# A change to a kernel

A Trainium2 kernel in Tile for eight cores. Each change is traced through the code before it is run; then its result is given, and at the end why.

## The inputs

From the reference program:

~~~python
kernel_name = 'mk_flamingo_gated_d1_seqx_r4_0173ec'
~~~

The reference program's inputs, by name, type and shape, before any split over the cores:

~~~text
x: bfloat16 [4, 512, 256]
ctx_1024: bfloat16 [4, 512, 256]
g_xattn: bfloat16 [1]
g_ffn: bfloat16 [1]
L0_xattn_Wq: bfloat16 [256, 256]
L0_xattn_bq: bfloat16 [256]
L0_xattn_Wk: bfloat16 [256, 256]
L0_xattn_bk: bfloat16 [256]
L0_xattn_Wv: bfloat16 [256, 256]
L0_xattn_bv: bfloat16 [256]
L0_xattn_Wo: bfloat16 [256, 256]
L0_xattn_bo: bfloat16 [256]
L0_ffn_w_router: bfloat16 [256, 8]
L0_ffn_fc1_w: bfloat16 [8, 256, 512]
L0_ffn_fc2_w: bfloat16 [8, 256, 256]
L0_ffn_gate_w: bfloat16 [256, 512]
L0_ffn_up_w: bfloat16 [256, 512]
L0_ffn_down_w: bfloat16 [512, 256]
~~~

## The kernel

This version passes the check below.

~~~python
from contextlib import ExitStack
from concourse import mybir
from concourse.masks import make_identity
import concourse.bass as bass
AF = mybir.ActivationFunctionType
ALU = mybir.AluOpType
AX = mybir.AxisListType
ET = mybir.EngineType
BF = mybir.dt.bfloat16
F32 = mybir.dt.float32
F32R = mybir.dt.float32r
SAFE = 280.0
def input_shard_spec():
    return {
        "x": (("core_a", "core_b"), "hbm", None),
        "ctx_1024": (("core_a", "core_b"), None, None),
    }
def kernel(tc, ins, outs):
    nc = tc.nc
    out = outs[0]
    with (
        tc.sbuf_pool(name="const", bufs=1) as cst,
        tc.sbuf_pool(name="work", bufs=2) as wk,
        tc.sbuf_pool(name="pp", bufs=8) as ppool,
        tc.psum_pool(name="ps_m", bufs=2) as ps_m,
        tc.psum_pool(name="ps_o", bufs=1) as ps_o,
        tc.psum_pool(name="ps_y", bufs=1) as ps_y,
        ExitStack() as late,
    ):
        early = ExitStack()
        ps_s = early.enter_context(tc.psum_pool(name="ps_s", bufs=2))
        x_sb = cst.tile([128, 2, 256], BF, name="x_sb")
        c_sb = cst.tile([128, 4, 256], BF, name="c_sb")
        w_sb = {n: cst.tile([128, 2, 256], BF, name=n) for n in ("Wk", "Wq", "Wv", "Wo")}
        def wload(eng, n):
            eng.dma_start(out=w_sb[n][:], in_=ins["L0_xattn_" + n][:, :].rearrange("(t p) d -> p t d", p=128))
        def wload_half(eng, n, t):
            eng.dma_start(out=w_sb[n][:, t, :], in_=ins["L0_xattn_" + n][t * 128:(t + 1) * 128, :])
        xv = ins["x"][0].rearrange("(t p) d -> t p d", p=128)
        cv = ins["ctx_1024"][0].rearrange("(t p) d -> p t d", p=128)
        rows = cst.tile([1, 4, 256], BF, name="rows")
        def row_load(i, n):
            nc.sync.dma_start(out=rows[:, i, :], in_=ins["L0_xattn_" + n][None, :])
        nc.sync.dma_start(out=x_sb[:, 0, :], in_=xv[0])
        wload_half(nc.scalar, "Wk", 0)
        nc.sync.dma_start(out=c_sb[:, 0:2, :], in_=cv[:, 0:2])
        wload_half(nc.scalar, "Wq", 0)
        nc.scalar.preload_act_table(AF.Exp)
        nc.sync.dma_start(out=c_sb[:, 2:4, :], in_=cv[:, 2:4])
        row_load(0, "bq")
        wload_half(nc.sync, "Wk", 1)
        wload_half(nc.sync, "Wq", 1)
        wload(nc.sync, "Wv")
        nc.sync.dma_start(out=x_sb[:, 1, :], in_=xv[1])
        row_load(1, "bv")
        row_load(2, "bo")
        grow = cst.tile([1, 2], BF, name="grow")
        nc.sync.dma_start(out=grow[:, 0:1], in_=ins["g_xattn"][None, :])
        nc.sync.dma_start(out=grow[:, 1:2], in_=ins["g_ffn"][None, :])
        wload(nc.sync, "Wo")
        wr = cst.tile([128, 2, 8], BF, name="wr")
        nc.sync.dma_start(out=wr[:], in_=ins["L0_ffn_w_router"][:, :].rearrange("(t p) e -> p t e", p=128))
        gate = cst.tile([128, 2, 512], BF, name="gate")
        up = cst.tile([128, 2, 512], BF, name="up")
        down = cst.tile([128, 4, 256], BF, name="down")
        fc1 = cst.tile([128, 8, 2, 512], BF, name="fc1")
        fc2 = cst.tile([128, 8, 2, 256], BF, name="fc2")
        nc.sync.dma_start(out=gate[:], in_=ins["L0_ffn_gate_w"][:, :].rearrange("(t p) e -> p t e", p=128))
        nc.sync.dma_start(out=up[:], in_=ins["L0_ffn_up_w"][:, :].rearrange("(t p) e -> p t e", p=128))
        nc.sync.dma_start(out=down[:], in_=ins["L0_ffn_down_w"][:, :].rearrange("(t p) e -> p t e", p=128))
        for e in range(0, 8, 2):
            nc.sync.dma_start(out=fc1[:, e:e + 2], in_=ins["L0_ffn_fc1_w"][e:e + 2].rearrange("e (t p) f -> p e t f", p=128))
            nc.sync.dma_start(out=fc2[:, e:e + 2], in_=ins["L0_ffn_fc2_w"][e:e + 2].rearrange("e (t p) f -> p e t f", p=128))
        warm = cst.tile([128, 512], BF, name="warm")
        nc.vector.memset(warm[:], 0.0)
        ident = cst.tile([128, 128], BF, name="ident")
        make_identity(nc, ident[:])
        mhalf = cst.tile([128, 1], F32, name="mhalf")
        nc.vector.memset(mhalf[:], -0.5)
        ones = cst.tile([1, 128], BF, name="ones")
        nc.vector.memset(ones[:], 1.0)
        c256 = cst.tile([128, 128], BF, name="c256")
        nc.vector.memset(c256[:], 1.0 / 256.0)
        vaug = cst.tile([128, 4, 16, 17], BF, name="vaug")
        nc.vector.memset(vaug[:, :, :, 16:17], 1.0)
        vaug2 = cst.tile([128, 4, 2, 2, 8, 17], BF, name="vaug2")
        pw = ps_s.tile([128, 512], F32, name="s")
        for _ in range(6):
            nc.tensor.matmul(pw[:], lhsT=warm[:, 0:128], rhs=warm[:], start=True, stop=True)
        hmask = cst.tile([128, 8], F32, name="hmask")
        nc.vector.tensor_reduce(out=hmask[:], in_=ident[:].rearrange("p (h s) -> p h s", s=16), axis=AX.X, op=ALU.add)
        hfull = cst.tile([128, 8, 128], BF, name="hfull")
        nc.gpsimd.tensor_copy(out=hfull[:], in_=hmask[:].unsqueeze(2).to_broadcast([128, 8, 128]))
        identf = cst.tile([128, 128], F32, name="identf")
        def ln_stats(src, tag):
            st = wk.tile([128, 6], F32, name="st" + tag)
            nc.vector.bn_stats(out=st[:], in_=src)
            return ln_rest(st, tag)
        def ln_rest(st, tag):
            mv = wk.tile([128, 2], F32, name="mv" + tag)
            nc.vector.bn_aggr(out=mv[:], in_=st[:])
            rs = wk.tile([128, 1], F32, name="rs" + tag)
            ve = wk.tile([128, 1], F32, name="ve" + tag)
            nc.vector.tensor_scalar(out=ve[:], in0=mv[:, 1:2], scalar1=1e-5, scalar2=None, op0=ALU.add)
            nc.gpsimd.tensor_tensor(out=rs[:], in0=ve[:], in1=mhalf[:], op=ALU.pow)
            return mv, rs
        def ln_apply(dst, src, mv, rs):
            nc.vector.tensor_scalar(out=dst, in0=src, scalar1=mv[:, 0:1], scalar2=rs[:], op0=ALU.subtract, op1=ALU.mult)
        def transpose_w(pool, tag, dst, src):
            pt = pool.tile([128, 2, 256], BF, name=tag)
            for ib in range(2):
                for ob in range(2):
                    nc.tensor.transpose(pt[:, ib, ob * 128:(ob + 1) * 128], src[:, ob, ib * 128:(ib + 1) * 128], ident[:])
            nc.vector.tensor_copy(out=dst[:], in_=pt[:])
        def transpose_half(pool, tag, dst, src, ob):
            pt = pool.tile([128, 2, 128], BF, name=tag)
            for ib in range(2):
                nc.tensor.transpose(pt[:, ib, :], src[:, ob, ib * 128:(ib + 1) * 128], ident[:])
            nc.vector.tensor_copy(out=dst[:, :, ob * 128:(ob + 1) * 128], in_=pt[:])
        xln = cst.tile([128, 2, 256], BF, name="xln")
        wkT, wqT, wvT = [cst.tile([128, 2, 256], BF, name=n) for n in ("wkT", "wqT", "wvT")]
        woT = cst.tile([128, 2, 256], F32R, name="woT")
        woTb = cst.tile([128, 2, 256], BF, name="woTb")
        ctxT = cst.tile([128, 2, 512], BF, name="ctxT")
        kT = cst.tile([128, 2, 512], BF, name="kT")
        qn = cst.tile([128, 2, 2, 128], BF, name="qn")
        qz = cst.tile([128, 2, 2, 8, 128], BF, name="qz")
        bqc = cst.tile([128, 2], F32, name="bqc")
        cn = cst.tile([128, 2, 2, 8, 16], F32, name="cn")
        def ctx_transpose(hf, pool, tag, copy):
            pt = pool.tile([128, 2, 256], BF, name=tag)
            for ib in range(2):
                for t in range(2):
                    nc.tensor.transpose(pt[:, ib, t * 128:(t + 1) * 128], c_sb[:, 2 * hf + t, ib * 128:(ib + 1) * 128], ident[:])
            copy(out=ctxT[:, :, hf * 256:(hf + 1) * 256], in_=pt[:])
        def xtrans(t, pool, tag):
            xT = wk.tile([128, 2, 128], BF, name="xT")
            pt = pool.tile([128, 2, 128], BF, name=tag)
            for ib in range(2):
                nc.tensor.transpose(pt[:, ib, :], xln[:, t, ib * 128:(ib + 1) * 128], ident[:])
            nc.vector.tensor_copy(out=xT[:], in_=pt[:])
            return xT
        def kproj(b, pool, tag):
            pk = pool.tile([128, 512], F32, name=tag)
            for hf in range(2):
                for ib in range(2):
                    ks = slice(hf * 256, (hf + 1) * 256)
                    nc.tensor.matmul(pk[:, ks], lhsT=wkT[:, ib, b * 128:(b + 1) * 128], rhs=ctxT[:, ib, ks], start=ib == 0, stop=ib == 1)
            return pk
        def qproj(t, b, xT, first=False):
            pq = ps_m.tile([128, 128], F32, name="m")
            for ib in range(2):
                nc.tensor.matmul(pq[:], lhsT=wqT[:, ib, b * 128:(b + 1) * 128], rhs=xT[:, ib, :], start=ib == 0, stop=ib == 1)
            if first:
                nc.vector.scalar_tensor_tensor(
                    out=qz[:, b, t, 0:2, :], in0=pq[:].unsqueeze(1).to_broadcast([128, 2, 128]), scalar=bqc[:, b:b + 1],
                    in1=hfull[:, 0:2, :], op0=ALU.add, op1=ALU.mult)
            nc.vector.tensor_scalar(out=qn[:, b, t, :], in0=pq[:], scalar1=bqc[:, b:b + 1], scalar2=None, op0=ALU.add)
        def qmask(t, b, h, n):
            nc.vector.tensor_tensor(
                out=qz[:, b, t, h:h + n, :], in0=qn[:, b, t:t + 1, :].to_broadcast([128, n, 128]),
                in1=hfull[:, h:h + n, :], op=ALU.mult)
        def vproj(k2):
            pv = ps_m.tile([128, 2, 256], F32, name="m")
            for kk in range(2):
                kb = 2 * k2 + kk
                for ib in range(2):
                    nc.tensor.matmul(pv[:, kk, :], lhsT=ctxT[:, ib, kb * 128:(kb + 1) * 128], rhs=wvT[:, ib, :], start=ib == 0, stop=ib == 1)
            nc.vector.tensor_copy(out=vaug[:, 2 * k2:2 * k2 + 2, :, 0:16], in_=pv[:].rearrange("p k (h s) -> p k h s", s=16))
        class Att:
            def __init__(self, t):
                self.t = t
                self.p = {}
            def scores(self, i):
                b, h = i // 4, (2 * i) % 8
                s = ps_s.tile([128, 4, 256], F32, name="s")
                for kb in range(4):
                    nc.tensor.matmul(
                        s[:, kb, :], lhsT=kT[:, b, kb * 128:(kb + 1) * 128],
                        rhs=qz[:, b, self.t, h:h + 2, :].rearrange("p h q -> p (h q)"), start=True, stop=True)
                p = ppool.tile([128, 4, 2, 128], BF, name="p")
                nc.scalar.activation(out=p[:].rearrange("p k h q -> p (k h q)"), in_=s[:].rearrange("p k q -> p (k q)"), func=AF.Exp, scale=0.25)
                self.p[i] = p
            def pv(self, i):
                if i == 0:
                    self.po = (ps_y if self.t else ps_o).tile([128, 16, 17], F32, name="y" if self.t else "po")
                p = self.p.pop(i)
                for hh in range(2):
                    h = 2 * i + hh
                    for kb in range(4):
                        nc.tensor.matmul(self.po[:, h, :], lhsT=p[:, kb, hh, :], rhs=vaug[:, kb, h, :], start=kb == 0, stop=kb == 3)
            def normalise(self):
                rc = wk.tile([128, 16], F32, name="rc")
                nc.vector.reciprocal(out=rc[:], in_=self.po[:, :, 16])
                nc.vector.tensor_tensor(
                    out=cn[:, :, self.t], in0=self.po[:, :, 0:16].rearrange("p (b h) s -> p b h s", b=2),
                    in1=rc[:].rearrange("p (b h) -> p b h", b=2).unsqueeze(3).to_broadcast([128, 2, 8, 16]), op=ALU.mult)
        def safe_attention():
            cnv = cn[:].rearrange("p b t h s -> p b (t h) s")
            qzv = qz[:].rearrange("p b t h q -> p b (t h) q")
            vv = vaug2[:].rearrange("p k b t h s -> p k b (t h) s")
            for t in range(2):
                nc.vector.tensor_copy(out=vaug2[:, :, :, t], in_=vaug[:].rearrange("p k (b h) s -> p k b h s", b=2))
            for b in range(2):
                with tc.For_i(0, 16) as i:
                    vh = wk.tile([128, 4, 17], BF, name="vh")
                    nc.vector.tensor_copy(out=vh[:], in_=vv[:, :, b, bass.ds(i, 1), :].rearrange("p k a s -> p k (a s)"))
                    s = ps_m.tile([128, 512], F32, name="m")
                    nc.tensor.matmul(s[:], lhsT=qzv[:, b, bass.ds(i, 1), :].rearrange("p a q -> p (a q)"), rhs=kT[:, b, :], start=True, stop=True)
                    nm = wk.tile([128, 1], F32, name="nm")
                    nc.vector.reduce_max(out=nm[:], in_=s[:], axis=AX.X)
                    nc.vector.tensor_scalar(out=nm[:], in0=nm[:], scalar1=-0.25, scalar2=None, op0=ALU.mult)
                    p = wk.tile([128, 512], BF, name="psafe")
                    nc.scalar.activation(out=p[:], in_=s[:], func=AF.Exp, scale=0.25, bias=nm[:])
                    ptp = ps_m.tile([128, 4, 128], BF, name="m")
                    for kb in range(4):
                        nc.tensor.transpose(ptp[:, kb, :], p[:, kb * 128:(kb + 1) * 128], ident[:])
                    pT = wk.tile([128, 4, 128], BF, name="psafeT")
                    nc.vector.tensor_copy(out=pT[:], in_=ptp[:])
                    po = ps_o.tile([128, 17], F32, name="po")
                    for kb in range(4):
                        nc.tensor.matmul(po[:], lhsT=pT[:, kb, :], rhs=vh[:, kb, :], start=kb == 0, stop=kb == 3)
                    rc = wk.tile([128, 1], F32, name="rcs")
                    nc.vector.reciprocal(out=rc[:], in_=po[:, 16:17])
                    nc.vector.tensor_scalar(out=cnv[:, b, bass.ds(i, 1), :].rearrange("p a s -> p (a s)"), in0=po[:, 0:16], scalar1=rc[:], scalar2=None, op0=ALU.mult)
        tg = cst.tile([128, 2], F32, name="tg")
        borow = cst.tile([1, 256], BF, name="borow")
        wrc = cst.tile([128, 2, 8], F32, name="wrc")
        class Post:
            def __init__(self, t):
                self.t = t
                self.x1 = wk.tile([128, 256], F32, name="x1")
                self.x2T = wk.tile([128, 2, 128], BF, name="x2T")
                self.x2s = wk.tile([128, 8, 2, 128], BF, name="x2s")
                self.se = wk.tile([128, 8], BF, name="se")
            def run(self, copy):
                t, x1, x2T = self.t, self.x1, self.x2T
                ptt = ps_m.tile([128, 2, 128], F32, name="m")
                for ib in range(2):
                    nc.tensor.transpose(ptt[:, ib, :], cn[:, ib, t].rearrange("p h s -> p (h s)"), identf[:])
                cT = wk.tile([128, 2, 128], F32R, name="cT")
                nc.vector.tensor_copy(out=cT[:], in_=ptt[:])
                px = ps_m.tile([128, 256], F32, name="m")
                nc.tensor.matmul(px[:], lhsT=ones[:], rhs=borow[:], start=True, stop=False)
                yield
                for ib in range(2):
                    nc.tensor.matmul(px[:], lhsT=cT[:, ib, :], rhs=woT[:, ib, :], start=False, stop=ib == 1)
                nc.vector.scalar_tensor_tensor(out=x1[:], in0=px[:], scalar=tg[:, 0:1], in1=x_sb[:, t, :], op0=ALU.mult, op1=ALU.add)
                mv, rs = ln_stats(x1[:], "b")
                yield
                p1 = ps_m.tile([128, 2, 128], F32, name="m")
                for ib in range(2):
                    nc.tensor.transpose(p1[:, ib, :], x1[:, ib * 128:(ib + 1) * 128], identf[:])
                x1T = wk.tile([128, 2, 128], F32, name="x1T")
                copy(out=x1T[:], in_=p1[:])
                x2 = wk.tile([128, 256], BF, name="x2")
                ln_apply(x2[:], x1[:], mv, rs)
                yield
                pl = ps_m.tile([128, 8], F32, name="m")
                for ib in range(2):
                    nc.tensor.matmul(pl[:], lhsT=x1T[:, ib, :], rhs=wrc[:, ib, :], start=ib == 0, stop=ib == 1)
                mx = wk.tile([128, 8], F32, name="mx")
                nc.vector.max(out=mx[:], in_=pl[:])
                df = wk.tile([128, 1], F32, name="df")
                nc.vector.tensor_scalar(out=df[:], in0=mx[:, 0:1], scalar1=mx[:, 1:2], scalar2=rs[:], op0=ALU.subtract, op1=ALU.mult)
                th = wk.tile([128, 1], F32, name="th")
                nc.scalar.activation(out=th[:], in_=df[:], func=AF.Tanh, scale=0.5)
                m1 = wk.tile([128, 8], F32, name="m1")
                nc.vector.tensor_scalar(out=m1[:], in0=pl[:], scalar1=mx[:, 0:1], scalar2=None, op0=ALU.is_ge)
                c2 = wk.tile([128, 8], F32, name="c2")
                nc.vector.tensor_scalar(out=c2[:], in0=pl[:], scalar1=mx[:, 1:2], scalar2=0.5, op0=ALU.is_ge, op1=ALU.mult)
                dd = wk.tile([128, 8], F32, name="dd")
                nc.vector.tensor_tensor(out=dd[:], in0=m1[:], in1=c2[:], op=ALU.subtract)
                yield
                p2 = ps_m.tile([128, 2, 128], BF, name="m")
                for ib in range(2):
                    nc.tensor.transpose(p2[:, ib, :], x2[:, ib * 128:(ib + 1) * 128], ident[:])
                nc.vector.tensor_copy(out=x2T[:], in_=p2[:])
                nc.vector.scalar_tensor_tensor(out=self.se[:], in0=dd[:], scalar=th[:], in1=c2[:], op0=ALU.mult, op1=ALU.add)
            def spread(self, hf, copy):
                x2T, se = self.x2T, self.se
                sb = wk.tile([128, 4, 128], BF, name="sb")
                pe = ps_o.tile([128, 4, 128], F32, name="po")
                for q in range(4):
                    e = 4 * hf + q
                    nc.tensor.matmul(pe[:, q, :], lhsT=se[:, e:e + 1].to_broadcast([128, 128]), rhs=ident[:], start=True, stop=True)
                copy(out=sb[:], in_=pe[:])
                for q in range(4):
                    e = 4 * hf + q
                    eng = nc.gpsimd if q % 2 else nc.vector
                    eng.tensor_tensor(out=self.x2s[:, e], in0=x2T[:], in1=sb[:, q:q + 1, :].to_broadcast([128, 2, 128]), op=ALU.mult)
        class Ffn:
            def __init__(self, post):
                self.post = post
                self.h = {}
            def unit(self, u):
                self.up(u, ps_f.tile([128, 512], F32, name="f")[:])
                self.silu(u)
            def up(self, u, ph):
                po = self.post
                for m in range(4):
                    for ib in range(2):
                        if u < 2:
                            w = (gate if m < 2 else up)[:, ib, u * 256 + (m % 2) * 128:u * 256 + (m % 2 + 1) * 128]
                            r = po.x2T[:, ib, :]
                        else:
                            w = fc1[:, u - 2, ib, m * 128:(m + 1) * 128]
                            r = po.x2T[:, ib, :] if m < 2 else po.x2s[:, u - 2, ib, :]
                        nc.tensor.matmul(ph[:, m * 128:(m + 1) * 128], lhsT=w, rhs=r, start=ib == 0, stop=ib == 1)
                self.h[u] = ph
            def silu(self, u):
                ph = self.h[u]
                sl = wk.tile([128, 256], BF, name="sl", bufs=3)
                nc.scalar.activation(out=sl[:], in_=ph[:, 0:256], func=AF.Silu)
                self.h[u] = (ph, sl)
            def mul(self, u):
                ph, sl = self.h[u]
                h = wk.tile([128, 2, 128], BF, name="h", bufs=12)
                nc.vector.tensor_tensor(out=h[:].rearrange("p a b -> p (a b)"), in0=ph[:, 256:512], in1=sl[:], op=ALU.mult)
                self.h[u] = h
            def fc2(self, u, c=None):
                if u == 0:
                    w = 256 if c is None else 128
                    self.y = getattr(self, "y", {})
                    self.y[c] = (ps_o if c else ps_y).tile([128, w], F32, name="po" if c else "y")
                h = self.h[u]
                for kb in range(2):
                    w = down[:, 2 * u + kb, :] if u < 2 else fc2[:, u - 2, kb, :]
                    if c is not None:
                        w = w[:, c * 128:(c + 1) * 128]
                    nc.tensor.matmul(self.y[c][:], lhsT=h[:, kb, :], rhs=w, start=u == 0 and kb == 0, stop=u == 9 and kb == 1)
            def finish(self, c=None):
                t = self.post.t
                cs = slice(0, 256) if c is None else slice(c * 128, (c + 1) * 128)
                nc.vector.scalar_tensor_tensor(
                    out=mine[t if c is None else t + c][:], in0=self.y[c][:], scalar=tg[:, 1:2], in1=self.post.x1[:, cs], op0=ALU.mult, op1=ALU.add)
        order = ExitStack()
        order.enter_context(tc.manual_schedule(engines={ET.PE, ET.Activation, ET.DVE, ET.Pool}))
        mvA, rsA = ln_stats(x_sb[:, 0, :], "a")
        nc.gpsimd.tensor_copy(out=identf[:], in_=ident[:])
        transpose_half(ps_m, "m", wkT, w_sb["Wk"], 0)
        ln_apply(xln[:, 0, :], x_sb[:, 0, :], mvA, rsA)
        ctx_transpose(0, ps_y, "y", nc.scalar.copy)
        transpose_half(ps_m, "m", wqT, w_sb["Wq"], 0)
        xT = xtrans(0, ps_o, "po")
        ctx_transpose(1, ps_m, "m", nc.vector.tensor_copy)
        stB = wk.tile([128, 6], F32, name="stB")
        pbq = ps_o.tile([128, 2], F32, name="po")
        for ib in range(2):
            nc.tensor.matmul(pbq[:, ib:ib + 1], lhsT=rows[:, 0, ib * 128:(ib + 1) * 128], rhs=ones[:, 0:1], start=True, stop=True)
        nc.vector.tensor_copy(out=bqc[:], in_=pbq[:])
        pk0 = kproj(0, ps_s, "s")
        nc.scalar.copy(out=kT[:, 0, :], in_=pk0[:])
        qproj(0, 0, xT, first=True)
        transpose_half(ps_y, "y", wkT, w_sb["Wk"], 1)
        qmask(0, 0, 2, 2)
        transpose_half(ps_m, "m", wqT, w_sb["Wq"], 1)
        A, B = Att(0), Att(1)
        A.scores(0)
        A.scores(1)
        pk1 = kproj(1, ps_y, "y")
        qmask(0, 0, 4, 4)
        transpose_w(ps_m, "m", wvT, w_sb["Wv"])
        vproj(0)
        A.scores(2)
        nc.vector.tensor_copy(out=kT[:, 1, :], in_=pk1[:])
        qproj(0, 1, xT)
        qmask(0, 1, 0, 4)
        vproj(1)
        A.scores(3)
        A.pv(0)
        qmask(0, 1, 4, 4)
        nc.vector.bn_stats(out=stB[:], in_=x_sb[:, 1, :])
        mvB, rsB = ln_rest(stB, "a")
        A.scores(4)
        A.pv(1)
        ln_apply(xln[:, 1, :], x_sb[:, 1, :], mvB, rsB)
        A.scores(5)
        xT = xtrans(1, ps_y, "y")
        A.pv(2)
        qm = cst.tile([128, 2], F32, name="qm")
        km = cst.tile([128, 2], F32, name="km")
        nc.vector.tensor_reduce(out=km[:], in_=kT[:], axis=AX.X, op=ALU.max, apply_absolute_value=True)
        A.scores(6)
        A.pv(3)
        qproj(1, 0, xT)
        qproj(1, 1, xT)
        qmask(1, 0, 0, 8)
        A.scores(7)
        A.pv(4)
        qmask(1, 1, 0, 8)
        B.scores(0)
        A.pv(5)
        pb = ps_m.tile([128, 4], F32, name="m")
        for ib in range(2):
            nc.tensor.matmul(pb[:, ib:ib + 1], lhsT=rows[:, 1, ib * 128:(ib + 1) * 128], rhs=ones[:, 0:1], start=True, stop=True)
        nc.tensor.matmul(pb[:, 2:4], lhsT=ones[:], rhs=grow[:], start=True, stop=True)
        bvc = cst.tile([128, 2], BF, name="bvc")
        gc = cst.tile([128, 2], F32, name="gc")
        nc.vector.tensor_copy(out=bvc[:], in_=pb[:, 0:2])
        nc.vector.tensor_copy(out=gc[:], in_=pb[:, 2:4])
        nc.scalar.activation(out=tg[:], in_=gc[:], func=AF.Tanh)
        transpose_w(ps_m, "m", woTb, w_sb["Wo"])
        nc.gpsimd.tensor_copy(out=woT[:], in_=woTb[:])
        B.scores(1)
        A.pv(6)
        A.pv(7)
        A.normalise()
        pbo = ps_m.tile([1, 256], F32, name="m")
        for ib in range(2):
            nc.tensor.matmul(pbo[:], lhsT=bvc[:, ib:ib + 1], rhs=woTb[:, ib, :], start=ib == 0, stop=ib == 1)
        nc.vector.tensor_tensor(out=borow[:], in0=pbo[:], in1=rows[:, 2, :], op=ALU.add)
        pwr = ps_m.tile([128, 8], F32, name="m")
        for ib in range(2):
            nc.tensor.matmul(pwr[:], lhsT=c256[:], rhs=wr[:, ib, :], start=ib == 0, stop=ib == 1)
        for ib in range(2):
            nc.vector.tensor_tensor(out=wrc[:, ib, :], in0=wr[:, ib, :], in1=pwr[:], op=ALU.subtract)
        post = [Post(0), Post(1)]
        ga = post[0].run(nc.vector.tensor_copy)
        B.scores(2)
        B.pv(0)
        next(ga)
        B.scores(3)
        next(ga)
        B.pv(1)
        B.scores(4)
        next(ga)
        B.pv(2)
        B.scores(5)
        next(ga)
        B.pv(3)
        B.scores(6)
        next(ga, None)
        B.pv(4)
        fa, fb = Ffn(post[0]), Ffn(post[1])
        B.scores(7)
        for u in range(2):
            fa.up(u, ps_m.tile([128, 512], F32, name="m")[:])
        B.pv(5)
        post[0].spread(0, nc.vector.tensor_copy)
        B.pv(6)
        early_h = [ps_s.tile([128, 2, 512], F32, name="s")]
        for u in range(2, 4):
            fa.up(u, early_h[0][:, u - 2, :])
        B.pv(7)
        B.normalise()
        gb = post[1].run(nc.scalar.copy)
        early_h.append(ps_s.tile([128, 2, 512], F32, name="s"))
        for u in range(4, 6):
            fa.up(u, early_h[1][:, u - 4, :])
        fa.silu(0)
        fa.silu(1)
        fa.mul(0)
        fa.mul(1)
        next(gb)
        fa.silu(2)
        fa.silu(3)
        fa.fc2(0)
        fa.mul(2)
        next(gb)
        fa.mul(3)
        fa.fc2(1)
        post[0].spread(1, nc.scalar.copy)
        fa.silu(4)
        fa.silu(5)
        early.close()
        ps_f = late.enter_context(tc.psum_pool(name="ps_f", bufs=4, reuse_waits="tile"))
        bm = cst.tile([1, 16], F32, name="bm")
        bms = cst.tile([1, 8, 16], F32, name="bms")
        bx = cst.tile([1, 1], F32, name="bx")
        fl = cst.tile([1, 1], mybir.dt.int32, name="fl")
        qk = cst.tile([128, 2], F32, name="qk")
        def bound(b):
            nc.vector.tensor_reduce(out=qm[:, b:b + 1], in_=qn[:, b].rearrange("p t q -> p (t q)"), axis=AX.X, op=ALU.max, apply_absolute_value=True)
        def bound2():
            nc.vector.tensor_tensor(out=qk[:], in0=qm[:], in1=km[:], op=ALU.mult)
            pf = ps_m.tile([1, 2, 8], F32, name="m")
            for b in range(2):
                nc.tensor.matmul(pf[:, b, :], lhsT=qk[:, b:b + 1], rhs=hmask[:], start=True, stop=True)
            nc.vector.tensor_copy(out=bm[:], in_=pf[:].rearrange("p b h -> p (b h)"))
        def flagged():
            nc.vector.tensor_reduce(out=bx[:], in_=bms[:].rearrange("p r h -> p (r h)"), axis=AX.X, op=ALU.max)
            nc.vector.tensor_scalar(out=fl[:], in0=bx[:], scalar1=SAFE, scalar2=None, op0=ALU.is_ge)
        mine = [cst.tile([128, w], BF, name="mine%d" % i) for i, w in enumerate((256, 128, 128))]
        every = [cst.tile([128, 8, 256], BF, name="every%d" % i) for i in range(2)]
        part = [every[0][:], every[1][:, :, 0:128], every[1][:, :, 128:256]]
        ov = out.rearrange("b (h t p) d -> t p (b h) d", p=128, h=2)
        def send(cc, i):
            inc = cc.remote_dma_broadcast_einops(part[i], mine[i][:], remote_sem=cc.sems[i], repeat="R p f -> S p R f")
            cc.wait_inc(cc.sems[i], inc, acquire=[part[i]])
            if i != 1:
                nc.sync.dma_start(out=ov[min(i, 1)], in_=every[min(i, 1)][:])
        seq = [(fa, u) for u in range(10)] + [(fb, u) for u in range(10)]
        with tc.collective(replica_groups=[list(range(8))], shared_outs=[bms[:]] + [e[:] for e in every], sems=4) as cc:
            def share():
                inc = cc.remote_dma_broadcast_einops(bms[:], bm[:], remote_sem=cc.sems[3], repeat="R p f -> S p R f")
                cc.wait_inc(cc.sems[3], inc, acquire=[bms[:]])
            stages = {7: lambda: next(gb), 8: lambda: next(gb, None), 13: lambda: bound(0), 14: lambda: bound(1), 15: bound2, 16: share,
                      9: lambda: post[1].spread(0, nc.scalar.copy), 10: lambda: post[1].spread(1, nc.scalar.copy)}
            def down_proj(i, c=0):
                f, u = seq[i]
                if f is fa:
                    f.fc2(u)
                else:
                    f.fc2(u, c)
            down_proj(2)
            for i in range(6, len(seq)):
                f, u = seq[i]
                f.unit(u)
                if i == 6:
                    next(gb)
                    fa.mul(4)
                f, u = seq[i - 1]
                f.mul(u)
                stages.get(i, lambda: None)()
                down_proj(i - 3)
                if i == 12:
                    fa.finish()
                    send(cc, 0)
            down_proj(17)
            fb.mul(9)
            for v in range(1):
                fb.fc2(v, 1)
            down_proj(18)
            for v in range(1, 6):
                fb.fc2(v, 1)
            down_proj(19)
            fb.finish(0)
            send(cc, 1)
            for v in range(6, 10):
                fb.fc2(v, 1)
            fb.finish(1)
            send(cc, 2)
            flagged()
        order.close()
        flag = nc.values_load(fl[0:1, 0:1], min_val=0, max_val=1)
        with tc.If(flag, preferred_fallthrough_block=False):
            safe_attention()
            for t in range(2):
                po = Post(t)
                for _ in po.run(nc.vector.tensor_copy):
                    pass
                for hf in range(2):
                    po.spread(hf, nc.vector.tensor_copy)
                f = Ffn(po)
                for u in range(10):
                    f.unit(u)
                    f.mul(u)
                    for c in (0, 1) if t else (None,):
                        f.fc2(u, c)
                for c in (0, 1) if t else (None,):
                    f.finish(c)
            with tc.collective(replica_groups=[list(range(8))], shared_outs=[e[:] for e in every], sems=3) as cc:
                for i in range(3):
                    send(cc, i)
~~~

## The check

Each version is built for the chip and then run in the instruction-level simulator with its race detector on. The run must end, and the outputs must be finite and agree with the reference within bounds. A version can fail by a data race, a semaphore race, a deadlock, NaN or inf, wrong values, a read of memory that it has not written, or a refusal by the build. The simulator fills memory that was never written with NaN and refuses most reads of bytes that still belong to an earlier tile. Tile gives a tile its slot at its first write; tiles of one tag take their slots in the order in which the code first writes them, while other ready work may be reordered; a deadlock over slots is found when the kernel is built.

## Change 1, to the kernel above

~~~diff
--- before.py
+++ after.py
@@ -43,10 +43,9 @@
             nc.sync.dma_start(out=rows[:, i, :], in_=ins["L0_xattn_" + n][None, :])
         nc.sync.dma_start(out=x_sb[:, 0, :], in_=xv[0])
         wload_half(nc.scalar, "Wk", 0)
-        nc.sync.dma_start(out=c_sb[:, 0:2, :], in_=cv[:, 0:2])
+        nc.sync.dma_start(out=c_sb[:], in_=cv)
         wload_half(nc.scalar, "Wq", 0)
         nc.scalar.preload_act_table(AF.Exp)
-        nc.sync.dma_start(out=c_sb[:, 2:4, :], in_=cv[:, 2:4])
         row_load(0, "bq")
         wload_half(nc.sync, "Wk", 1)
         wload_half(nc.sync, "Wq", 1)
@@ -85,12 +84,8 @@
         nc.vector.memset(vaug[:, :, :, 16:17], 1.0)
         vaug2 = cst.tile([128, 4, 2, 2, 8, 17], BF, name="vaug2")
         pw = ps_s.tile([128, 512], F32, name="s")
-        for _ in range(6):
+        for _ in range(5):
             nc.tensor.matmul(pw[:], lhsT=warm[:, 0:128], rhs=warm[:], start=True, stop=True)
-        hmask = cst.tile([128, 8], F32, name="hmask")
-        nc.vector.tensor_reduce(out=hmask[:], in_=ident[:].rearrange("p (h s) -> p h s", s=16), axis=AX.X, op=ALU.add)
-        hfull = cst.tile([128, 8, 128], BF, name="hfull")
-        nc.gpsimd.tensor_copy(out=hfull[:], in_=hmask[:].unsqueeze(2).to_broadcast([128, 8, 128]))
         identf = cst.tile([128, 128], F32, name="identf")
         def ln_stats(src, tag):
             st = wk.tile([128, 6], F32, name="st" + tag)
@@ -133,12 +128,12 @@
                 for t in range(2):
                     nc.tensor.transpose(pt[:, ib, t * 128:(t + 1) * 128], c_sb[:, 2 * hf + t, ib * 128:(ib + 1) * 128], ident[:])
             copy(out=ctxT[:, :, hf * 256:(hf + 1) * 256], in_=pt[:])
-        def xtrans(t, pool, tag):
+        def xtrans(t, pool, tag, copy=nc.vector.tensor_copy):
             xT = wk.tile([128, 2, 128], BF, name="xT")
             pt = pool.tile([128, 2, 128], BF, name=tag)
             for ib in range(2):
                 nc.tensor.transpose(pt[:, ib, :], xln[:, t, ib * 128:(ib + 1) * 128], ident[:])
-            nc.vector.tensor_copy(out=xT[:], in_=pt[:])
+            copy(out=xT[:], in_=pt[:])
             return xT
         def kproj(b, pool, tag):
             pk = pool.tile([128, 512], F32, name=tag)
@@ -156,8 +151,8 @@
                     out=qz[:, b, t, 0:2, :], in0=pq[:].unsqueeze(1).to_broadcast([128, 2, 128]), scalar=bqc[:, b:b + 1],
                     in1=hfull[:, 0:2, :], op0=ALU.add, op1=ALU.mult)
             nc.vector.tensor_scalar(out=qn[:, b, t, :], in0=pq[:], scalar1=bqc[:, b:b + 1], scalar2=None, op0=ALU.add)
-        def qmask(t, b, h, n):
-            nc.vector.tensor_tensor(
+        def qmask(t, b, h, n, eng=nc.vector):
+            eng.tensor_tensor(
                 out=qz[:, b, t, h:h + n, :], in0=qn[:, b, t:t + 1, :].to_broadcast([128, n, 128]),
                 in1=hfull[:, h:h + n, :], op=ALU.mult)
         def vproj(k2):
@@ -336,21 +331,26 @@
                     out=mine[t if c is None else t + c][:], in0=self.y[c][:], scalar=tg[:, 1:2], in1=self.post.x1[:, cs], op0=ALU.mult, op1=ALU.add)
         order = ExitStack()
         order.enter_context(tc.manual_schedule(engines={ET.PE, ET.Activation, ET.DVE, ET.Pool}))
+        hmask = cst.tile([128, 8], F32, name="hmask")
+        nc.vector.tensor_reduce(out=hmask[:], in_=ident[:].rearrange("p (h s) -> p h s", s=16), axis=AX.X, op=ALU.add)
+        hfull = cst.tile([128, 8, 128], BF, name="hfull")
+        nc.gpsimd.tensor_copy(out=hfull[:], in_=hmask[:].unsqueeze(2).to_broadcast([128, 8, 128]))
         mvA, rsA = ln_stats(x_sb[:, 0, :], "a")
         nc.gpsimd.tensor_copy(out=identf[:], in_=ident[:])
         transpose_half(ps_m, "m", wkT, w_sb["Wk"], 0)
         ln_apply(xln[:, 0, :], x_sb[:, 0, :], mvA, rsA)
+        transpose_half(ps_m, "m", wqT, w_sb["Wq"], 0)
         ctx_transpose(0, ps_y, "y", nc.scalar.copy)
-        transpose_half(ps_m, "m", wqT, w_sb["Wq"], 0)
-        xT = xtrans(0, ps_o, "po")
         ctx_transpose(1, ps_m, "m", nc.vector.tensor_copy)
+        xT = xtrans(0, ps_o, "po", nc.scalar.copy)
         stB = wk.tile([128, 6], F32, name="stB")
         pbq = ps_o.tile([128, 2], F32, name="po")
         for ib in range(2):
             nc.tensor.matmul(pbq[:, ib:ib + 1], lhsT=rows[:, 0, ib * 128:(ib + 1) * 128], rhs=ones[:, 0:1], start=True, stop=True)
         nc.vector.tensor_copy(out=bqc[:], in_=pbq[:])
         pk0 = kproj(0, ps_s, "s")
-        nc.scalar.copy(out=kT[:, 0, :], in_=pk0[:])
+        for hf in range(2):
+            nc.scalar.copy(out=kT[:, 0, hf * 256:(hf + 1) * 256], in_=pk0[:, hf * 256:(hf + 1) * 256])
         qproj(0, 0, xT, first=True)
         transpose_half(ps_y, "y", wkT, w_sb["Wk"], 1)
         qmask(0, 0, 2, 2)
@@ -358,20 +358,20 @@
         A, B = Att(0), Att(1)
         A.scores(0)
         A.scores(1)
-        pk1 = kproj(1, ps_y, "y")
         qmask(0, 0, 4, 4)
         transpose_w(ps_m, "m", wvT, w_sb["Wv"])
-        vproj(0)
+        pk1 = kproj(1, ps_y, "y")
         A.scores(2)
         nc.vector.tensor_copy(out=kT[:, 1, :], in_=pk1[:])
+        vproj(0)
         qproj(0, 1, xT)
         qmask(0, 1, 0, 4)
-        vproj(1)
+        nc.vector.bn_stats(out=stB[:], in_=x_sb[:, 1, :])
+        mvB, rsB = ln_rest(stB, "a")
         A.scores(3)
         A.pv(0)
+        vproj(1)
         qmask(0, 1, 4, 4)
-        nc.vector.bn_stats(out=stB[:], in_=x_sb[:, 1, :])
-        mvB, rsB = ln_rest(stB, "a")
         A.scores(4)
         A.pv(1)
         ln_apply(xln[:, 1, :], x_sb[:, 1, :], mvB, rsB)
@@ -379,16 +379,17 @@
         xT = xtrans(1, ps_y, "y")
         A.pv(2)
         qm = cst.tile([128, 2], F32, name="qm")
-        km = cst.tile([128, 2], F32, name="km")
-        nc.vector.tensor_reduce(out=km[:], in_=kT[:], axis=AX.X, op=ALU.max, apply_absolute_value=True)
+        km = cst.tile([128, 2, 2], F32, name="km")
         A.scores(6)
         A.pv(3)
         qproj(1, 0, xT)
         qproj(1, 1, xT)
-        qmask(1, 0, 0, 8)
+        qmask(1, 0, 0, 4)
+        qmask(1, 0, 4, 4, nc.gpsimd)
+        qmask(1, 1, 0, 4, nc.gpsimd)
+        qmask(1, 1, 4, 4, nc.gpsimd)
         A.scores(7)
         A.pv(4)
-        qmask(1, 1, 0, 8)
         B.scores(0)
         A.pv(5)
         pb = ps_m.tile([128, 4], F32, name="m")
@@ -434,10 +435,10 @@
         B.pv(4)
         fa, fb = Ffn(post[0]), Ffn(post[1])
         B.scores(7)
+        post[0].spread(0, nc.vector.tensor_copy)
         for u in range(2):
             fa.up(u, ps_m.tile([128, 512], F32, name="m")[:])
         B.pv(5)
-        post[0].spread(0, nc.vector.tensor_copy)
         B.pv(6)
         early_h = [ps_s.tile([128, 2, 512], F32, name="s")]
         for u in range(2, 4):
@@ -470,10 +471,16 @@
         bx = cst.tile([1, 1], F32, name="bx")
         fl = cst.tile([1, 1], mybir.dt.int32, name="fl")
         qk = cst.tile([128, 2], F32, name="qk")
-        def bound(b):
-            nc.vector.tensor_reduce(out=qm[:, b:b + 1], in_=qn[:, b].rearrange("p t q -> p (t q)"), axis=AX.X, op=ALU.max, apply_absolute_value=True)
+        def extremes(n):
+            if n < 4:
+                b, hf = n // 2, n % 2
+                o, v = km[:, hf, b:b + 1], kT[:, b, hf * 256:(hf + 1) * 256]
+            else:
+                o, v = qm[:, n - 4:n - 3], qn[:, n - 4].rearrange("p t q -> p (t q)")
+            nc.vector.tensor_reduce(out=o, in_=v, axis=AX.X, op=ALU.max, apply_absolute_value=True)
         def bound2():
-            nc.vector.tensor_tensor(out=qk[:], in0=qm[:], in1=km[:], op=ALU.mult)
+            nc.vector.tensor_tensor(out=qk[:], in0=km[:, 0], in1=km[:, 1], op=ALU.max)
+            nc.vector.tensor_tensor(out=qk[:], in0=qk[:], in1=qm[:], op=ALU.mult)
             pf = ps_m.tile([1, 2, 8], F32, name="m")
             for b in range(2):
                 nc.tensor.matmul(pf[:, b, :], lhsT=qk[:, b:b + 1], rhs=hmask[:], start=True, stop=True)
@@ -495,7 +502,8 @@
             def share():
                 inc = cc.remote_dma_broadcast_einops(bms[:], bm[:], remote_sem=cc.sems[3], repeat="R p f -> S p R f")
                 cc.wait_inc(cc.sems[3], inc, acquire=[bms[:]])
-            stages = {7: lambda: next(gb), 8: lambda: next(gb, None), 13: lambda: bound(0), 14: lambda: bound(1), 15: bound2, 16: share,
+            stages = {7: lambda: next(gb), 8: lambda: next(gb, None), 17: bound2, 18: share,
+                      **{11 + n: (lambda n=n: extremes(n)) for n in range(6)},
                       9: lambda: post[1].spread(0, nc.scalar.copy), 10: lambda: post[1].spread(1, nc.scalar.copy)}
             def down_proj(i, c=0):
                 f, u = seq[i]
~~~

### Trace

1. Hunks in the order of the diff.
 - Loads: two `c_sb` DMAs become one over `c_sb[:]`.
 - Warm-up matmuls go from 6 to 5; `hmask`/`hfull` leave this spot.
 - `xtrans` gains `copy=`; `qmask` gains `eng=`.
 - `hmask`/`hfull` reappear inside `manual_schedule`.
 - Prologue: the `wqT` half-transpose moves ahead of `ctx_transpose(0…)`; `xtrans(0…)` follows `ctx_transpose(1…)` and evacuates by `nc.scalar.copy`; the copy into `kT[:, 0]` is split into two halves.
 - Attention A: `kproj(1)` (tag "y"), `vproj(0)`, `vproj(1)` (tag "m") and the `stB` statistics move.
 - `km` becomes `[128, 2, 2]`, and its reduce leaves; three `qmask` calls go to GpSimd.
 - `spread(0)` of `post[0]` moves ahead of `fa.up` (tags "po", "m").
 - `extremes(n)` replaces `bound(b)`; `bound2` merges two halves of `km`; the stage keys change.

2. Context load. `cv` is `(t p) d -> p t d`, so shape [128, 4, 256], equal to `c_sb`. Both context transposes now depend on one DMA. No bytes are lost, and the cost is only timing.

3. Warm-up. Each of five matmuls has `start=True, stop=True` on `pw`, whose data nobody reads. One fewer leaves nothing unwritten.

4. Are `hmask` and `hfull` bound and written before use? They are locals of `kernel` used by closures; the first call that needs them is `qproj(0, 0, xT, first=True)`, after their new definitions. DVE runs the reduce of `ident` first and Pool then copies into `hfull`, before the `rs` power and `identf`. DVE's reduce waits only on `make_identity`, which precedes. Closed.

5. Prologue slots. Tag "m" has two slots: the `wkT` half takes one, the `wqT` half the other, and `ctx_transpose(1)` reuses the first after DVE's `wkT` copy. DVE order is `hmask`, statistics, `wkT` copy, `ln_apply`, `wqT` copy, context copy, `bqc` copy. PE order is `wkT`, `wqT`, context 0 ("y"), context 1 ("m"), `xT` ("po"), `pbq` ("po"). `pbq` waits for ACT's `xT` copy; ACT's only copy ahead of that is the context-0 copy. No cycle. ScalarE may read PSUM and write SBUF, so the new evacuation operand is legal.

6. Split `kT[:, 0]` copies. `kproj` fills columns 0–255 and 256–511 of one bank with two closed groups. Could ACT read the first half while PE writes the second? The Trainium skill's PSUM page makes that a collision within one bank and quadrant, and the Tile description says same-bank pairs of two engines within a tensor are serialised. All `kproj` matmuls also precede both copies in the code. The two halves cover the 512 columns that `scores` reads.

7. `kproj(1)` in tag "y". The earlier owner is `transpose_half(ps_y, "y", wkT, w_sb["Wk"], 1)`, evacuated by DVE before `qmask(0, 0, 4, 4)`. `pk1` reads `wkT[:, ib, 128:256]`, written by that copy. DVE copies `pk1` to `kT[:, 1]` after the `wvT` copy; the first reader is `A.scores(4)` (`b = 4 // 4 = 1`), later. `xtrans(1, ps_y, "y")` waits for that copy. Closed.

8. `vproj` against `pv`. The new order is: `vproj(0)`, `qproj(0, 1, xT)`, `qmask(0, 1, 0, 4)`, statistics, `A.scores(3)`, `A.pv(0)`, `vproj(1)`. Which `kb` does each touch? `vproj(k2)` writes
 `vaug[:, 2 * k2:2 * k2 + 2, :, 0:16]`:
 `vproj(0)` gives kb 0 and 1, `vproj(1)` gives kb 2 and 3. Does `A.pv(0)` need all four?
 Its loop is `for kb in range(4)` with `rhs=vaug[:, kb, h, :]`. At i=0, hh=0, h=0: trips kb=0 and kb=1 read written values, kb=2 reads `vaug[:, 2, 0, 0:17]`, kb=3 reads `vaug[:, 3, 0, 0:17]`. At hh=1, h=1 the same blocks are read.

9. Who else writes `vaug[:, 2:4, 0:2, 0:16]` before that? The only other writer is `nc.vector.memset(vaug[:, :, :, 16:17], 1.0)`, which covers column 16 alone. `vaug` lives in the `bufs=1` pool `cst`, is allocated once and never rotated, so no earlier value stands in those bytes. Columns 0–15 of kb 2 and 3 are unwritten when `A.pv(0)` is traced.

10. Could scheduling save it by running `vproj(1)` first? The dependency recorded is read then write, because `A.pv(0)` is traced first; the DVE copy of `vproj(1)` must wait for the `A.pv(0)` matmuls. `manual_schedule` also covers PE and DVE, so the PE order is as written. The read before the write is therefore certain on every schedule. In the earlier text, `vproj(1)` stood before `A.scores(3)`/`A.pv(0)`, and this move takes it across the read.

11. What follows the read: those 2 × 16 columns per partition for kb 2 and 3 (heads 0 and 1) are NaN fill. If the read were let through, `po[:, 0, :]` and `po[:, 1, :]` would become NaN in columns 0–15, then `cn` through `A.normalise()`, then `cT`, `px` and the output. Only heads 0 and 1 are hit: `A.pv(1)` comes after `vproj(1)`.

12. `stB` moved earlier: it needs the `x_sb[:, 1, :]` DMA, queued before these; `mvB`, `rsB` are read by `ln_apply` later. Tag "a" statistics have two slots, and the first pair's reader `ln_apply(xln[:, 0, :]…)` is already traced. Closed.

13. `qmask` on GpSimd: inputs `qn` and `hfull`, output `qz`, all SBUF bf16, so the rule that GpSimd cannot touch PSUM is kept. `A.scores(6)` reads heads 4:6 of `qz[:, 1, 0]` in code before either version's `qmask(1, 0, …)`. Check: i=6 gives b=1, h=(12)%8=4. `Att.t` is 0, and the layout is `qz[:, b, t]`, while `qmask(t, b, h, n)` takes t first; so `qmask(1, 0, …)` is t=1, b=0, needed by `B.scores(0)`. The t=0, b=1 block comes from `qmask(0, 1, 0, 4)` and `qmask(0, 1, 4, 4)`; the second stands before `A.scores(4)`, and `A.scores(6)` (h=4:6) follows it. `B.scores(0)` is after all four new calls. Closed.

14. This also corrects step 8's reading of `qproj(0, 1, xT)`: it is t=0, b=1, and supplies `qn[:, 1, 0]` for those masks. The finding in step 9 is unaffected.

15. `spread(0)` earlier: `se` and `x2T` come from the last part of `ga`, run at `next(ga, None)` before. Tag "po" is free after `A.normalise()`. `sb` and the PSUM tile are copied by DVE before anything else wants them. Closed.

16. `extremes`: n=0..3 write `km[:, hf, b]` for (b, hf) = (0,0), (0,1), (1,0), (1,1) at i=11..14; n=4, 5 write `qm[:, 0]`, `qm[:, 1]` at i=15, 16. `bound2` at 17 reads all, and `share` at 18 reads `bm`. Both keys lie within `range(6, 20)`, and the lambda binds `n=n`. `flagged()` comes after. The semaphore `cc.sems[3]` is used once as before. Closed.

17. Weighing. One fault is certain on every schedule: `A.pv(0)` reads `vaug` for kb 2 and 3, columns 0–15, before `vproj(1)` writes them. Slots, queues and semaphores close. The forecast is a read of never-written SBUF, met first at the first `A.pv(0)` matmul with kb=2; its NaN fill would otherwise reach the output, so a report as NaN is the nearest alternative.

Verdict before the run: it reads memory that it has not written, or goes out of bounds (chance of passing: 3 in 100).

### Result

The version read memory that it had not written, or went out of bounds.

~~~text
concourse.bass_interp.WorkerFailure: Worker process crashed during simulation: 1 (exit code 1), 2 (exit code 1), 3 (exit code 1), 4 (exit code 1), 5 (exit code 1), 6 (exit code 1), 7 (exit code 1), 8 (exit code 1)
Worker 1 raised RuntimeError: Attempt to read data for sbuf tensor vaug_169 (id: 25) accessed memory that's partially uninitialized
(The other workers' errors are in this exception's `raised`, and on stderr.)
~~~

## Trying a fix

Step 9 found this fault. The uninitialized sbuf tensor `vaug_169` (id 25) is `vaug`, partially filled because `A.pv(0)` reads blocks kb 2 and 3 before `vproj(1)` writes columns 0–15; all 8 workers crash alike. The repair puts `vproj(1)` ahead of that read.

~~~diff
--- before.py
+++ after.py
@@ -370,6 +370,6 @@
         mvB, rsB = ln_rest(stB, "a")
         A.scores(3)
+        vproj(1)
         A.pv(0)
-        vproj(1)
         qmask(0, 1, 4, 4)
         A.scores(4)
~~~

With `vproj(1)` between `A.scores(3)` and `A.pv(0)`, both halves of `vaug` are written before the first read, and column 16 by the memset. The two "m" slots were last held by `vproj(0)` and `qproj(0, 1, xT)`, whose DVE readers come earlier, so no cycle arises. No bytes are added. The remaining risk is a fault hidden behind the crash, in the moved masks, `spread(0)` or `extremes`; their orders close on reading. Chance of passing: 89 in 100.

The patched version passed the check.

The pass confirms that `vproj(1)` ahead of `A.pv(0)` cures the fault; the patched version was not run on a chip. It gives up only the delay of `vproj(1)` behind `A.pv(0)`; its move behind `A.scores(3)` and the statistics stays. The moved masks, `spread(0)` and `extremes` passed together, and none was tested alone. "all 8 workers crash alike" holds for exit code 1; an error text is printed only for worker 1.

## Why change 1 failed

The deciding rule is in the code: all four key blocks must be written before the first `pv`. A read traced before its write gets no dependency on it, and `manual_schedule` covers PE and DVE. Before the change, the place of `vproj(1)` ahead of `A.pv(0)` protected the read.

A chip would be harmed as well (not run): heads 0 and 1 of the first query tile would take leftover SBUF bytes for half of their keys.

The trace in hindsight. Steps 8 to 10 decided it: the two blocks that each `vproj` writes, the four that `pv` reads, and the order in which the two calls are traced.

Two sentences elsewhere are wrong. Step 14 speaks of correcting step 8's reading of `qproj(0, 1, xT)`, but step 8 only lists that call. Step 15 says that `sb` is copied by DVE, while DVE copies the PSUM tile into `sb`, and the multiplies that read `sb` alternate between DVE and GpSimd. Neither touches the finding.

The result settles the doubt in step 17 whether NaN would be reported instead: the unwritten read stopped the run first. Steps 5 and 15 on slots are borne out: a deadlock over slots is found when the kernel is built, and this version was built and reached the simulation; the patched version, which keeps those edits, passed.

To carry over. When a producer that fills a tile in parts is moved past a consumer, list which parts each call writes and which each trip of the consumer reads, and check that every part is written in the code before the first trip that reads it.
